# A change to a kernel

A Trainium2 kernel in Tile for eight cores. Each change is traced through the code before it is run; then its result is given, and at the end why.

## The inputs

From the reference program:

~~~python
kernel_name = 'mk_seq_preln_d1_jaxref_r4_bf00db'
~~~

The reference program's inputs, by name, type and shape, before any split over the cores:

~~~text
L0_attn_x: bfloat16 [1, 4096, 256]
L0_attn_rms_w: bfloat16 [256]
L0_attn_W_in: bfloat16 [256, 1024]
L0_attn_conv_w: bfloat16 [512, 1, 4]
L0_attn_conv_b: bfloat16 [512]
L0_attn_W_x: bfloat16 [512, 544]
L0_attn_W_dt: bfloat16 [512, 512]
L0_attn_A_log: bfloat16 [512, 16]
L0_attn_W_out: bfloat16 [512, 256]
L0_ffn_w1: bfloat16 [8, 256, 704]
L0_ffn_w3: bfloat16 [8, 256, 704]
L0_ffn_w2: bfloat16 [8, 704, 256]
~~~

## The kernel

This version passes the check below.

~~~python
import numpy as np
from contextlib import ExitStack
import concourse.tile as tile
from concourse import mybir, bass
from concourse.masks import make_identity
ALU = mybir.AluOpType
AF = mybir.ActivationFunctionType
BF = mybir.dt.bfloat16
F32 = mybir.dt.float32
G8 = [list(range(8))]
EPS = 1e-5
T = 512
H = 256
NS = 8
NCH = 8
def input_shard_spec():
    return {"L0_attn_A_log": (("core_a", "core_b"), "hbm")}
def kernel(tc, ins, outs):
    nc = tc.nc
    x_d = ins["L0_attn_x"]
    out = outs[0]
    tri = np.zeros((8, 8), np.float32)
    for r in range(8):
        tri[r, :r] = 1.0
    tri_d = nc.inline_tensor(tri, name="tri")
    with ExitStack() as st:
        const = st.enter_context(tc.tile_pool(name="const", bufs=1))
        work = st.enter_context(tc.tile_pool(name="work", bufs=2))
        dram = st.enter_context(tc.tile_pool(name="dram", bufs=1, space=bass.MemoryType.DRAM))
        ps_ = st.enter_context(tc.tile_pool(name="psum", bufs=1, space=bass.MemoryType.PSUM))
        big = st.enter_context(tc.tile_pool(name="big", bufs=2))
        sm = st.enter_context(tc.tile_pool(name="sm", bufs=2))
        def psum(tag, dtype=F32, shape=(128, T)):
            return ps_.tile(list(shape), dtype, name="ps_" + tag, tag=tag, bufs=2 if tag in ("A", "bx") else 1)
        fb = [big.tile([128, 4608], BF, name=f"fb{i}", tag="ffw", bufs=4) for i in range(4)]
        xb = big.tile([128, 2048], BF, name="xb", tag="wT")
        gb = [big.tile([128, 2048], BF, name=f"gb{i}", tag="G") for i in range(2)]
        dts = big.tile([128, 8, T], BF, name="dts", tag="ae", bufs=3)
        uTs = big.tile([128, 8, T], BF, name="uTs", tag="ae", bufs=3)
        def carve(buf, off, shape):
            v = buf[:, off:off + int(np.prod(shape))]
            pat = {1: "p a -> p a", 2: "p (a b) -> p a b", 3: "p (a b c) -> p a b c"}[len(shape)]
            return v.rearrange(pat, **dict(zip("abc"[:len(shape)], shape)))
        pid = nc.sync.partition_id()
        x_sb = carve(xb, 0, (4, 256))
        nc.sync.dma_start(out=x_sb.rearrange("i (pb par) d -> i pb (par d)", pb=2),
                          in_=x_d[0, bass.ds(pid * T, T), :].rearrange("(pb i par) d -> i pb (par d)", pb=2, par=2))
        xh_sb = carve(xb, 1024, (256,))
        nc.vector.memset(xh_sb, 0.0)
        nc.sync.dma_start(out=xh_sb[0:3, :], in_=x_d[0, bass.ds((pid + 7) % 8 * T + (T - 3), 3), :])
        def load(eng, t, src):
            eng.dma_start(out=t, in_=src)
            return t
        kp = "(k p) c -> p k c"
        wx = carve(fb[0], 0, (4, 544))
        wx_d = ins["L0_attn_W_x"][:, :].rearrange(kp, p=128)
        load(nc.scalar, wx[:, 0:2], wx_d[:, 0:2])
        alog = load(nc.scalar, const.tile([128, NS], BF, name="alog")[:], ins["L0_attn_A_log"][:, :])
        cw = load(nc.scalar, const.tile([128, 4, 4], BF, name="cw")[:], ins["L0_attn_conv_w"][:, :, :].rearrange("(b p) o k -> p b (o k)", p=128))
        load(nc.scalar, wx[:, 2:4], wx_d[:, 2:4])
        rmsw = load(nc.scalar, const.tile([128, 2], BF, name="rmsw")[:], ins["L0_attn_rms_w"][:].rearrange("(k p) -> p k", p=128))
        cb = load(nc.scalar, const.tile([128, 4], BF, name="cb")[:], ins["L0_attn_conv_b"][:].rearrange("(b p) -> p b", p=128))
        msk = const.tile([128, 8], F32, name="msk")
        nc.sync.dma_start(out=msk[:], in_=tri_d[bass.ds(pid, 1), :].rearrange("a b -> (a b)").partition_broadcast(128))
        wdt = load(nc.sync, carve(fb[0], 2176, (4, 512)), ins["L0_attn_W_dt"][:, :].rearrange(kp, p=128))
        win = load(nc.sync, carve(fb[1], 0, (2, 1024)), ins["L0_attn_W_in"][:, :].rearrange(kp, p=128))
        xF = const.tile([128, 4, 256], BF, name="xF")
        xv = x_d[0].rearrange("(m kk r t) d -> kk r t m d", m=4, kk=2, r=8)
        for kk in range(2):
            nc.sync.dma_start(out=xF[kk * 64:(kk + 1) * 64], in_=xv[kk, bass.ds(pid, 1)].rearrange("a t m d -> (a t) m d"))
        wo = load(nc.sync, const.tile([128, 4, 256], BF, name="wo")[:], ins["L0_attn_W_out"][:, :].rearrange(kp, p=128))
        ident = const.tile([128, 128], BF, name="ident")
        make_identity(nc, ident[:])
        def diag(o, src, n):
            nc.gpsimd.affine_select(o, src.unsqueeze(2).to_broadcast([128, n, 128]), [[0, n], [1, 128]],
                                    ALU.is_equal, 0.0, base=0, channel_multiplier=-1)
        ord_ = st.enter_context(ExitStack())
        ET = mybir.EngineType
        ord_.enter_context(tc.manual_schedule(engines={ET.Activation, ET.DVE, ET.PE, ET.Pool, ET.SP}))
        half = const.tile([128, 4], F32, name="half")
        nc.vector.memset(half[:], -0.5)
        zero = const.tile([128, T], BF, name="zero")
        nc.vector.memset(zero[:], 0.0)
        def keep_warm(n, tag="m"):
            ps = psum(tag)
            for _ in range(n):
                nc.tensor.matmul(ps[:], zero[:, 0:128], zero[:], start=True, stop=True)
        keep_warm(8)
        warm = const.tile([128, 1], F32, name="warm")
        nc.scalar.activation(warm[:], half[:, 0:1], AF.Exp)
        negA = const.tile([128, NS], F32, name="negA")
        nc.scalar.activation(negA[:], alog, AF.Exp)
        nc.scalar.activation(warm[:], half[:, 0:1], AF.Silu)
        def moments(mv, srcs):
            for b, src in enumerate(srcs):
                stt = work.tile([128, 6], F32, name="stt", tag="stt")
                nc.vector.bn_stats(stt[:], src)
                nc.vector.bn_aggr(mv[:, b, :], stt[:])
        def norm_scale(sc, var):
            nc.vector.tensor_scalar(sc, var, 1.0 + EPS, EPS * EPS, ALU.mult, ALU.add)
            nc.gpsimd.tensor_tensor(sc, sc, half[:, 0:sc.shape[1]], ALU.pow)
        wxT = carve(fb[2], 0, (4, T))
        Mx = carve(fb[3], 0, (4, T))
        for i in range(4):
            tp = psum("A" if i % 2 else "bx", BF)
            for k in range(4):
                nc.tensor.transpose(tp[:, k * 128:(k + 1) * 128], wx[:, k, i * 128:(i + 1) * 128], ident[:])
            nc.scalar.copy(wxT[:, i, :], tp[:])
        keep_warm(4)
        def mx(k, eng):
            ps = psum("g" if k % 2 else "o")
            for i in range(4):
                nc.tensor.matmul(ps[:], wxT[:, i, k * 128:(k + 1) * 128], wdt[:, i, :], start=(i == 0), stop=(i == 3))
            eng(Mx[:, k, :], ps[:])
        srcs = [x_sb[:, b, :] for b in range(4)] + [xh_sb]
        mv = const.tile([128, 5, 2], F32, name="mv")
        sc = const.tile([128, 5], F32, name="sc")
        moments(mv[:, 0:2], srcs[0:2])
        norm_scale(sc[:, 0:2], mv[:, 0:2, 1])
        moments(mv[:, 2:5], srcs[2:5])
        norm_scale(sc[:, 2:5], mv[:, 2:5, 1])
        xn = carve(fb[1], 2048, (5, 256))
        def xnorm(b):
            nc.vector.tensor_scalar(xn[:, b, :], srcs[b], mv[:, b, 0:1], sc[:, b:b + 1], ALU.subtract, ALU.mult)
        xnorm(0)
        xnorm(1)
        rwf = const.tile([128, 2], F32, name="rwf")
        nc.vector.tensor_copy(rwf[:], rmsw)
        cwf = const.tile([128, 4, 4], F32, name="cwf")
        nc.vector.tensor_copy(cwf[:], cw)
        cbf = const.tile([128, 4], F32, name="cbf")
        nc.vector.tensor_copy(cbf[:], cb)
        nc.vector.tensor_scalar(negA[:], negA[:], -1.0, None, ALU.mult)
        nc.vector.tensor_tensor(sc[:, 4:5], sc[:, 4:5], msk[:, 0:1], ALU.mult)
        xnorm(2)
        xnorm(3)
        xnorm(4)
        dcw = carve(fb[2], 2048, (12, 128))
        diag(dcw, cw[:, 0:3].rearrange("p b k -> p (b k)"), 12)
        mvF = const.tile([128, 4, 2], F32, name="mvF")
        scF = const.tile([128, 4], F32, name="scF")
        rsF = const.tile([128, 4], F32, name="rsF")
        diagA = const.tile([128, NS, 128], BF, name="diagA")
        diag(diagA[:], negA[:], NS)
        mx(0, nc.scalar.copy)
        mx(1, nc.scalar.copy)
        moments(mvF[:, 0:2], [xF[:, m, :] for m in range(2)])
        xnT = carve(fb[1], 3328, (2, 3 + T))
        xsp = carve(fb[3], 2048, (4, 3 + T))
        xsT = const.tile([128, 4, 2, H], BF, name="xsT")
        for k in range(2):
            tp = psum("m" if k else "y", BF, (128, T + 128))
            for b in range(5):
                nc.tensor.transpose(tp[:, b * 128:(b + 1) * 128], xn[:, b, k * 128:(k + 1) * 128], ident[:])
            o = xnT[:, k, 3:3 + T].rearrange("p (pb i par) -> p pb par i", pb=2, par=2)
            i = tp[:, 0:T].rearrange("p (pb par i) -> p pb par i", pb=2, par=2)
            if k:
                nc.scalar.mul(o, i, rwf[:, k:k + 1])
                nc.scalar.mul(xnT[:, k, 0:3], tp[:, T:T + 3], rwf[:, k:k + 1])
            else:
                nc.vector.tensor_scalar(o, i, rwf[:, k:k + 1], None, ALU.mult)
                nc.vector.tensor_scalar(xnT[:, k, 0:3], tp[:, T:T + 3], rwf[:, k:k + 1], None, ALU.mult)
        mx(2, nc.vector.tensor_copy)
        ph = psum("m", F32, (128, 4, 4))
        for c in range(4):
            for k in range(2):
                nc.tensor.matmul(ph[:, c, 0:3], win[:, k, c * 128:(c + 1) * 128], xnT[:, k, 0:3], start=(k == 0), stop=(k == 1))
        nc.vector.tensor_copy(xsp[:, :, 0:3], ph[:, :, 0:3])
        moments(mvF[:, 2:3], [xF[:, 2, :]])
        for c in (3, 0, 1, 2):
            ps = psum("bx" if c % 2 else "A")
            for k in range(2):
                nc.tensor.matmul(ps[:], win[:, k, c * 128:(c + 1) * 128], xnT[:, k, 3:3 + T], start=(k == 0), stop=(k == 1))
            if c in (3, 1):
                nc.vector.tensor_copy(xsp[:, c, 3:3 + T], ps[:])
            else:
                nc.scalar.copy(xsp[:, c, 3:3 + T], ps[:])
        mx(3, nc.scalar.copy)
        moments(mvF[:, 3:4], [xF[:, 3, :]])
        norm_scale(scF[:], mvF[:, :, 1])
        nc.vector.tensor_scalar(rsF[:], mvF[:, :, 1], EPS, None, ALU.add)
        nc.gpsimd.tensor_tensor(rsF[:], rsF[:], half[:, 0:4], ALU.pow)
        xnF = carve(gb[0], 0, (4, 256))
        xnFT = carve(gb[1], 0, (2, T))
        xln = const.tile([128, 4, 256], BF, name="xln")
        cv = carve(gb[0], 1024, (2, T))
        nc.vector.tensor_scalar(cv[:, 0, :], xsp[:, 3, 0:T], cwf[:, 3, 0:1], None, ALU.mult)
        for k in range(1, 4):
            nc.vector.tensor_scalar(cv[:, 1, :], xsp[:, 3, k:k + T], cwf[:, 3, k:k + 1], None, ALU.mult)
            nc.vector.tensor_tensor(cv[:, 0, :], cv[:, 0, :], cv[:, 1, :], ALU.add)
        def act_silu(c, src):
            nc.scalar.activation(xsT[:, c], src.rearrange("q (p two) -> q two p", two=2), AF.Silu, bias=cbf[:, c:c + 1])
        for m in range(4):
            nc.vector.tensor_scalar(xnF[:, m, :], xF[:, m, :], mvF[:, m, 0:1], scF[:, m:m + 1], ALU.subtract, ALU.mult)
        for c in range(3):
            ps = psum("A" if c % 2 else "bx")
            for k in range(4):
                nc.tensor.matmul(ps[:], dcw[:, c * 4 + k, :], xsp[:, c, k:k + T], start=(k == 0), stop=(k == 3))
            act_silu(c, ps[:])
            if c == 1:
                act_silu(3, cv[:, 0, :])
        BCs = const.tile([128, 8, 64], BF, name="BCs")
        BCr = const.tile([128, 8, 64], BF, name="BCr")
        dtr = const.tile([128, 8, 3, H], BF, name="dtr")
        uTr = const.tile([128, 8, 4, 128], BF, name="uTr")
        psb = psum("m", F32, (128, 4, 32))
        for b in range(4):
            for k in range(4):
                nc.tensor.matmul(psb[:, b, :], xsT[:, k, b % 2, b // 2 * 128:(b // 2 + 1) * 128], wx[:, k, 512:544], start=(k == 0), stop=(k == 3))
        for j in range(2):
            nc.vector.tensor_copy(BCs[:, j, :].rearrange("p (bc b n) -> p bc b n", bc=2, b=4),
                                  psb[:].rearrange("p b (bc j n) -> p j bc b n", bc=2, j=2)[:, j])
        nc.vector.tensor_copy(BCs[:, 2:8, :].rearrange("p (c j) f -> p c (j f)", c=3),
                              BCs[:, 0:2, :].rearrange("p j f -> p (j f)").unsqueeze(1).to_broadcast([128, 3, 128]))
        def dt(c):
            ps = psum("A" if c % 2 else "bx")
            for k in range(4):
                nc.tensor.matmul(ps[:], Mx[:, k, c * 128:(c + 1) * 128], xsT[:, k].rearrange("p a b -> p (a b)"), start=(k == 0), stop=(k == 3))
            nc.scalar.activation(dts[:, 2 * c, :], ps[:], AF.Softplus)
            nc.vector.tensor_copy(dts[:, 2 * c + 1, :], dts[:, 2 * c, :])
            u = us[c] = work.tile([128, 2, H], BF, name="u", tag="u")
            nc.vector.tensor_tensor(u[:].rearrange("p a b -> p (a b)"), dts[:, 2 * c, :], xsT[:, c].rearrange("p a b -> p (a b)"), ALU.mult)
        def u_t(c):
            tp = psum("y" if c % 2 else "m", BF, (128, 4, 128))
            for b in range(4):
                nc.tensor.transpose(tp[:, b, :], us[c][:, b % 2, b // 2 * 128:(b // 2 + 1) * 128], ident[:])
            nc.vector.tensor_copy(uTs[:, 2 * c, :], tp[:].rearrange("p b d -> p (b d)"))
            nc.vector.tensor_copy(uTs[:, 2 * c + 1, :], uTs[:, 2 * c, :])
        resT = const.tile([128, 4, T], BF, name="resT")
        def gate_t(k):
            tp = psum("o" if k else "g", BF)
            for m in range(4):
                nc.tensor.transpose(tp[:, m * 128:(m + 1) * 128], xnF[:, m, k * 128:(k + 1) * 128], ident[:])
            nc.vector.tensor_scalar(xnFT[:, k, :], tp[:], rwf[:, k:k + 1], None, ALU.mult)
        def gate(c):
            ps = psum("o" if c % 2 else "g")
            for k in range(2):
                nc.tensor.matmul(ps[:], win[:, k, 512 + c * 128:512 + (c + 1) * 128], xnFT[:, k, :], start=(k == 0), stop=(k == 1))
            nc.scalar.activation(resT[:, c, :], ps[:], AF.Silu)
        a2a = "R P S F -> S P R F"
        def exchange(o, i):
            with tc.collective(replica_groups=G8, shared_outs=[o], sems=1) as cc:
                inc = cc.remote_dma_broadcast_einops(o, i, remote_sem=cc.sems[0], rearrange=a2a)
                cc.wait_inc(cc.sems[0], inc, acquire=[o])
        us = {}
        exchange(BCr[:], BCs[:])
        for c in range(4):
            dt(c)
        for c in range(4):
            u_t(c)
        exchange(dtr[:, :, 0:2, :].rearrange("p s a h -> p s (a h)"), dts[:])
        exchange(uTr[:].rearrange("p s b d -> p s (b d)"), uTs[:])
        for k in range(2):
            gate_t(k)
        for c in range(4):
            gate(c)
        nc.scalar.activation(warm[:], half[:, 0:1], AF.Exp)
        Ct = const.tile([128, 2, 128], BF, name="Ct")
        ct = const.tile([128, 2, 128], BF, name="ct")
        nc.vector.tensor_copy(Ct[:].rearrange("p pb (s r) -> p pb s r", s=8),
                              BCr[:, :, 32:64].rearrange("p s (pb r) -> p pb s r", pb=2))
        tp = psum("m", BF, (128, 2, 128))
        for pb in range(2):
            nc.tensor.transpose(tp[:, pb, :], Ct[:, pb, :], ident[:])
        nc.vector.tensor_copy(ct[:], tp[:])
        scr = dram.tile([128, H], BF, name="scr")
        nc.sync.dma_start(out=scr[:], in_=ct[:].rearrange("p a b -> p (a b)"))
        BB = const.tile([128, 8, 34], BF, name="BB")
        cbe = const.tile([128, 8, 2, NS], F32, name="cbe")
        cbs = const.tile([128, 8, 2], F32, name="cbs")
        def blocks(o, par):
            return BCr[:, :, o:o + 32].rearrange("p s (pb par n) -> p s pb par n", pb=2, par=2)[:, :, :, par, :]
        nc.vector.tensor_copy(BB[:, :, 0:16].rearrange("p s (pb n) -> p s pb n", pb=2), blocks(0, 1))
        nc.vector.tensor_copy(BB[:, :, 16:32].rearrange("p s (pb n) -> p s pb n", pb=2), blocks(0, 0))
        nc.vector.tensor_tensor(cbe[:], blocks(0, 0), blocks(32, 0), ALU.mult)
        nc.vector.reduce_sum(cbs[:], cbe[:], axis=mybir.AxisListType.X)
        nc.vector.tensor_copy(BB[:, :, 32:34], cbs[:])
        cbcs, dBs, wTs, aes, Gs, bxs, hs, hps, ys_, ysns, yrs, w_, marks = ({} for _ in range(13))
        def load_c(s):
            t = cbcs[s] = big.tile([128, 2, NS, H], BF, name="cbc", tag="cbc")
            for par in range(2):
                nc.sync.dma_start(out=t[:, par].rearrange("p n t -> p (n t)"),
                                  in_=scr[s * 16 + par * 8:s * 16 + par * 8 + 8, :].rearrange("a t -> (a t)").partition_broadcast(128))
        def diag_b(s, part):
            if part == 0:
                dBs[s] = big.tile([128, 34, 128], BF, name="dB", tag="dB")
            a, b = ((0, 16), (16, 34))[part]
            diag(dBs[s][:, a:b], BB[:, s, a:b], b - a)
        load_c(0)
        load_c(1)
        diag_b(0, 0)
        diag_b(0, 1)
        for m in range(4):
            nc.vector.tensor_scalar(xln[:, m, :], xF[:, m, :], mvF[:, m, 0:1], rsF[:, m:m + 1], ALU.subtract, ALU.mult)
        def pair_dt(s):
            nc.vector.tensor_tensor(dtr[:, s, 2, :], dtr[:, s, 0, :], dtr[:, s, 1, :], ALU.add)
        def pair_cut(s):
            nc.vector.memset(dtr[:, s, 2, 0:1], 1e30)
        def odd_decay(s, g):
            if g == 0:
                wTs[s] = big.tile([128, 2, NS, 128], BF, name="wT", tag="wT")
            sl = slice(4 * g, 4 * g + 4)
            for pb in range(2):
                ps = psum("A")
                nc.tensor.matmul(ps[:], dtr[:, s, 1, pb * 128:(pb + 1) * 128], diagA[:, sl, :].rearrange("p a b -> p (a b)"), start=True, stop=True)
                nc.scalar.activation(wTs[s][:, pb, sl, :].rearrange("p a b -> p (a b)"), ps[:], AF.Exp)
        def odd_times_u(s, g):
            t = wTs[s][:, :, 4 * g:4 * g + 4, :]
            nc.vector.tensor_tensor(t, t, uTr[:, s, 0:4:2, :].unsqueeze(2).to_broadcast([128, 2, 4, 128]), ALU.mult)
        def decays(s, g):
            if g == 0:
                aes[s] = big.tile([128, 2, NS, H], BF, name="ae", tag="ae", bufs=3)
                Gs[s] = big.tile([128, NS, H], BF, name="G", tag="G")
            for n in range(4 * g, 4 * g + 4):
                nc.scalar.activation(aes[s][:, :, n, :], dtr[:, s, 0:3:2, :], AF.Exp, scale=negA[:, n:n + 1])
            sl = slice(4 * g, 4 * g + 4)
            nc.gpsimd.tensor_tensor(Gs[s][:, sl, :], aes[s][:, 0, sl, :], cbcs[s][:, 0, sl, :], ALU.mult)
        def bx(s, g):
            n0 = 2 * g
            t = bxs[s, g] = psum("bx", F32, (128, 2, H))
            for pb in range(2):
                nc.tensor.matmul(t[:, :, pb * 128:(pb + 1) * 128], uTr[:, s, pb * 2 + 1, :], dBs[s][:, pb * 8 + n0:pb * 8 + n0 + 2, :], start=(pb == 0), stop=False, skip_group_check=True)
            for pb in range(2):
                for j in range(2):
                    nc.tensor.matmul(t[:, j, pb * 128:(pb + 1) * 128], wTs[s][:, pb, n0 + j, :], dBs[s][:, 16 + pb * 8 + n0 + j, :], start=False, stop=(s == 0 and pb == 1 and j == 1), skip_group_check=True)
            if s:
                nc.tensor.matmul(t[:, :, 0], ident[:], a0h[s][:, n0:n0 + 2], start=False, stop=True, skip_group_check=True)
        a0h = {}
        a0 = const.tile([128, NCH, NS], F32, name="a0")
        dt0 = const.tile([128, NCH], F32, name="dt0")
        def first_decays():
            nc.vector.tensor_tensor(dt0[:], dtr[:, :, 0, 0], dtr[:, :, 1, 0], ALU.add)
            nc.vector.tensor_tensor(a0[:], dt0[:].unsqueeze(2).to_broadcast([128, NCH, NS]), negA[:].unsqueeze(1).to_broadcast([128, NCH, NS]), ALU.mult)
        def carry(s, gg):
            sl = slice(4 * gg, 4 * gg + 4)
            if gg == 0:
                a0h[s] = work.tile([128, NS], BF, name="a0h", tag="a0h")
            nc.vector.tensor_tensor(a0h[s][:, sl], a0[:, s, sl], hs[s - 1, gg][:, :, H - 1], ALU.mult)
        def scans(s, g):
            gg, n0 = g // 2, 2 * g
            if g % 2 == 0:
                hs[s, gg] = sm.tile([128, 4, H], BF, name="h", tag=f"h{gg}")
            h = hs[s, gg]
            k = g % 2 * 2
            marks[s, g] = nc.vector.tensor_tensor_scan(h[:, k:k + 2, :].rearrange("p n t -> p (n t)"), aes[s][:, 1, n0:n0 + 2, :].rearrange("p n t -> p (n t)"),
                                                   bxs[s, g][:].rearrange("p n t -> p (n t)"), 0.0, ALU.mult, ALU.add)
        def times_c(s, gg):
            sl = slice(4 * gg, 4 * gg + 4)
            hc = sm.tile([128, 4, H], BF, name="hc", tag="hc")
            gh = sm.tile([128, 4, H], BF, name="gh", tag="gh")
            h = hs[s, gg]
            nc.vector.tensor_tensor(hc[:], h[:], cbcs[s][:, 1, sl, :], ALU.mult)
            nc.vector.tensor_tensor(gh[:, :, 1:H], h[:, :, 0:H - 1], Gs[s][:, sl, 1:H], ALU.mult)
            if s:
                nc.vector.tensor_tensor(gh[:, :, 0], hs[s - 1, gg][:, :, H - 1], Gs[s][:, sl, 0], ALU.mult)
            else:
                nc.vector.memset(gh[:, :, 0:1], 0.0)
            hps[s, gg] = hc, gh
        def y_acc(s, gg):
            if gg == 0:
                y = ys_[s] = psum("y", F32, (128, 2, H))
                for pb in range(2):
                    nc.tensor.matmul(y[:, 0, pb * 128:(pb + 1) * 128], uTr[:, s, pb * 2, :], dBs[s][:, 32 + pb, :], start=(pb == 0), stop=False, skip_group_check=True)
            y = ys_[s]
            hc, gh = hps[s, gg]
            for par, o in ((1, hc), (0, gh)):
                for j in range(4):
                    nc.tensor.matmul(y[:, par, :], ident[:], o[:, j, :], start=False, stop=(gg == 1 and j == 3), skip_group_check=True)
        def y_out(s):
            ysns[s] = sm.tile([128, 8, 32, 2], BF, name="ysn", tag="ysn")
            nc.scalar.copy(ysns[s][:], ys_[s][:].rearrange("p par (r i) -> p r i par", r=8))
        def y_send(s):
            yr = yrs[s] = sm.tile([128, 8, 64], BF, name="yr", tag="yr", bufs=3)
            with tc.collective(replica_groups=G8, shared_outs=[yr[:]], sems=1) as cc:
                inc = cc.remote_dma_broadcast_einops(yr[:], ysns[s][:].rearrange("p r i a -> p r (i a)"), remote_sem=cc.sems[0], rearrange=a2a)
                cc.wait_inc(cc.sems[0], inc, acquire=[yr[:]])
        def load_ffn(e, after):
            t = big.tile([128, 4608], BF, name="ffw", tag="ffw", bufs=4)
            w1, w3, w2 = carve(t, 0, (2, 704)), carve(t, 1408, (2, 704)), carve(t, 2816, (6, 256))
            w_[e] = t, w2
            for o, i in ((w1, ins["L0_ffn_w1"][e].rearrange("(k p) f -> p k f", p=128)),
                         (w3, ins["L0_ffn_w3"][e].rearrange("(k p) f -> p k f", p=128)),
                         (w2[:, 0:5, :], ins["L0_ffn_w2"][e, 0:640, :].rearrange("(k p) f -> p k f", p=128)),
                         (w2[0:64, 5, :], ins["L0_ffn_w2"][e, 640:704, :])):
                d = nc.sync.dma_start(out=o, in_=i)
                tc.add_manual_dep(d.ins, after.ins.name, mybir.DependencyInfo(mybir.DependencyClass.Sync, mybir.DependencyReason.DATA), reason="behind the exchange")
        F = {"oo": psum("o", F32, (128, 2, 256))}
        def geo(u):
            m, kks = u
            return m, kks, 64 * len(kks), slice(kks[0] * 64, kks[-1] * 64 + 64)
        def ffn_in(u):
            m, kks, n, ts = geo(u)
            ys = sm.tile([128, 4, len(kks), 64], BF, name="ys", tag="ys", bufs=1)
            yz = sm.tile([128, 4, n], BF, name="yz", tag="yz", bufs=1)
            for i, kk in enumerate(kks):
                yv = yrs.pop(2 * m + kk)[:].rearrange("p (c j) t -> p j c t", j=2)
                nc.vector.tensor_tensor(ys[:, :, i, :], yv[:, 0], yv[:, 1], ALU.add)
            nc.vector.tensor_tensor(yz[:], ys[:].rearrange("p c k t -> p c (k t)"), resT[:, :, m * 128 + ts.start:m * 128 + ts.stop], ALU.mult)
            pso = F["o", u] = psum("bx", F32, (128, 256))[0:n] if m == 3 else F["oo"][:, m % 2, :]
            nc.tensor.matmul(pso, ident[:, ts], xF[:, m, :], start=True, stop=False, skip_group_check=True)
            nc.tensor.matmul(pso, ident[:, ts], xln[:, m, :], start=False, stop=False, skip_group_check=True)
            for c in range(4):
                nc.tensor.matmul(pso, yz[:, c, :], wo[:, c, :], start=False, stop=(c == 3), skip_group_check=True)
        def ffn_norm(u):
            m, kks, n, ts = geo(u)
            mv2 = F["mv", u] = work.tile([128, 1, 2], F32, name="mv2", tag="mv2")[0:n]
            rs2 = F["rs", u] = work.tile([128, 1], F32, name="rs2", tag="rs2")[0:n]
            stt = work.tile([128, 6], F32, name="stt2", tag="stt2")[0:n]
            nc.vector.bn_stats(stt, F["o", u])
            nc.vector.bn_aggr(mv2[:, 0, :], stt)
            nc.vector.tensor_scalar(rs2, mv2[:, :, 1], EPS, None, ALU.add)
            nc.gpsimd.tensor_tensor(rs2, rs2, half[0:n, 0:1], ALU.pow)
        def ffn_norm2(u):
            m, kks, n, ts = geo(u)
            nb = work.tile([128, 1], F32, name="nb", tag="nb")[0:n]
            nc.vector.tensor_scalar(nb, F["mv", u][:, 0, 0:1], F["rs", u], -1.0, ALU.mult, ALU.mult)
            xf = sm.tile([128, 256], BF, name="xf", tag="xf", bufs=1)[0:n]
            nc.scalar.activation(xf, F["o", u], AF.Identity, bias=nb, scale=F["rs", u])
            tp = psum("m", BF, (128, 2, n))
            for k in range(2):
                nc.tensor.transpose(tp[:, k, :], xf[:, k * 128:(k + 1) * 128], ident[0:n, 0:n])
            F["x", u] = sm.tile([128, 2, n], BF, name="xfT", tag="xfT", bufs=1)
            nc.scalar.copy(F["x", u][:], tp[:])
        def ffn_up(u, f0, f1, tags=("g", "m")):
            m, kks, n, ts = geo(u)
            x = F["x", u]
            gp, up = (psum(t, F32, (128, f1 - f0, n)) for t in tags)
            for i, ps in ((0, gp), (1, up)):
                for f in range(f0, f1):
                    for a, kk in enumerate(kks):
                        c = slice(a * 64, a * 64 + 64)
                        for k in range(2):
                            o = i * 1408 + k * 704 + f * 128
                            nc.tensor.matmul(ps[:, f - f0, c], w_[2 * m + kk][0][:, o:o + 128], x[:, k, c], start=(k == 0), stop=(k == 1))
            th = sm.tile([128, f1 - f0, n], F32, name="th", tag="th")
            nc.scalar.activation(th[:], gp[:], AF.Tanh, scale=0.5)
            F["u", u, f0] = gp, up, th
        def ffn_down(u, f0, f1):
            m, kks, n, ts = geo(u)
            gp, up, th = F["u", u, f0]
            sg = sm.tile([128, f1 - f0, n], BF, name="sg", tag="sg")
            hT = sm.tile([128, f1 - f0, n], BF, name="hT", tag="hT")
            nc.vector.scalar_tensor_tensor(sg[:], th[:], 1.0, gp[:], ALU.add, ALU.mult)
            nc.vector.scalar_tensor_tensor(hT[:], up[:], 0.5, sg[:], ALU.mult, ALU.mult)
            for f in range(f0, f1):
                kr = 64 if f == 5 else 128
                for a, kk in enumerate(kks):
                    c = slice(a * 64, a * 64 + 64)
                    nc.tensor.matmul(F["o", u][c, :], hT[0:kr, f - f0, c], w_[2 * m + kk][1][0:kr, f, :], start=False, stop=(f == 5), skip_group_check=True)
        def ffn_out(u):
            m, kks, n, ts = geo(u)
            osb = sm.tile([128, 256], BF, name="osb", tag="osb")[0:n]
            oall = sm.tile([128, 8, 256], BF, name="oall", tag="oall", bufs=1)[0:n]
            nc.scalar.copy(osb, F["o", u])
            with tc.collective(replica_groups=G8, shared_outs=[oall], sems=1, stream="out") as cc:
                inc = cc.remote_dma_broadcast_einops(oall, osb, remote_sem=cc.sems[0], repeat="R p f -> S p R f")
                cc.wait_inc(cc.sems[0], inc, acquire=[oall])
            for a, kk in enumerate(kks):
                t0 = (2 * m + kk) * T
                nc.sync.dma_start(out=out[0, t0:t0 + T, :].rearrange("(r t) d -> t r d", r=8), in_=oall[a * 64:(a + 1) * 64])
        pair = (0, 1)
        pair_dt(0)
        odd_decay(0, 0)
        first_decays()
        pair_cut(0)
        odd_times_u(0, 0)
        diag_b(1, 0)
        decays(0, 0)
        bx(0, 0)
        bx(0, 1)
        odd_decay(0, 1)
        pair_dt(1)
        decays(0, 1)
        nc.scalar.activation(a0[:], a0[:], AF.Exp)
        for g in range(2):
            odd_decay(1, g)
        for s in range(NCH):
            nx = s + 1 < NCH
            u_in = (s // 2 - 1, pair) if s >= 2 and s % 2 == 0 else None
            u_mid = (s // 2 - 1, pair) if s >= 3 and s % 2 == 1 else None
            if s:
                y_out(s - 1)
                y_send(s - 1)
            if s >= 4 and s % 2 == 0:
                ffn_out((s // 2 - 2, pair))
            if nx:
                diag_b(s + 1, 1)
            scans(s, 0)
            if s == 0:
                odd_times_u(0, 1)
            if nx:
                pair_cut(s + 1)
            bx(s, 2)
            if u_mid:
                ffn_norm(u_mid)
            if nx:
                decays(s + 1, 0)
            scans(s, 1)
            bx(s, 3)
            for e in {6: (5, 6), 7: (7,)}.get(s, (s - 1,) if s else ()):
                load_ffn(e, marks[s, 1])
            if nx:
                odd_times_u(s + 1, 0)
            if u_mid:
                ffn_norm2(u_mid)
            times_c(s, 0)
            if u_mid:
                ffn_up(u_mid, 0, 3)
            y_acc(s, 0)
            if nx:
                carry(s + 1, 0)
                decays(s + 1, 1)
            scans(s, 2)
            if nx:
                odd_times_u(s + 1, 1)
                if u_mid:
                    ffn_down(u_mid, 0, 3)
                    ffn_up(u_mid, 3, 6)
            elif u_mid:
                ffn_up(u_mid, 3, 6, ("A", "A"))
            scans(s, 3)
            if nx:
                bx(s + 1, 0)
                bx(s + 1, 1)
            if s + 2 < NCH:
                odd_decay(s + 2, 0)
                odd_decay(s + 2, 1)
            times_c(s, 1)
            y_acc(s, 1)
            if nx:
                carry(s + 1, 1)
            if s + 2 < NCH:
                load_c(s + 2)
                diag_b(s + 2, 0)
                pair_dt(s + 2)
            if u_mid and nx:
                ffn_down(u_mid, 3, 6)
            if u_in:
                ffn_in(u_in)
        y_out(7)
        y_send(7)
        u2, ua, ub = (2, pair), (3, (0,)), (3, (1,))
        ffn_in(ua)
        ffn_norm(ua)
        ffn_down(u2, 0, 3)
        ffn_down(u2, 3, 6)
        ffn_out(u2)
        ffn_norm2(ua)
        ffn_up(ua, 0, 6)
        ffn_in(ub)
        ffn_norm(ub)
        ffn_down(ua, 0, 6)
        ffn_norm2(ub)
        ffn_out(ua)
        ffn_up(ub, 0, 6)
        ffn_down(ub, 0, 6)
        ffn_out(ub)
        ord_.close()
~~~

## The check

Each version is built for the chip and then run in the instruction-level simulator with its race detector on. The run must end, and the outputs must be finite and agree with the reference within bounds. A version can fail by a data race, a semaphore race, a deadlock, NaN or inf, wrong values, a read of memory that it has not written, or a refusal by the build. The simulator fills memory that was never written with NaN and refuses most reads of bytes that still belong to an earlier tile. Tile gives a tile its slot at its first write; tiles of one tag take their slots in the order in which the code first writes them, while other ready work may be reordered; a deadlock over slots is found when the kernel is built.

## Change 1, to the kernel above

~~~diff
--- before.py
+++ after.py
@@ -14,7 +14,7 @@
 NS = 8
 NCH = 8
 def input_shard_spec():
-    return {"L0_attn_A_log": (("core_a", "core_b"), "hbm")}
+    return {"L0_attn_A_log": (("core_a", "core_b"), "hbm"), "L0_attn_W_dt": (None, ("core_a", "core_b"))}
 def kernel(tc, ins, outs):
     nc = tc.nc
     x_d = ins["L0_attn_x"]
@@ -58,12 +58,12 @@
         alog = load(nc.scalar, const.tile([128, NS], BF, name="alog")[:], ins["L0_attn_A_log"][:, :])
         cw = load(nc.scalar, const.tile([128, 4, 4], BF, name="cw")[:], ins["L0_attn_conv_w"][:, :, :].rearrange("(b p) o k -> p b (o k)", p=128))
         load(nc.scalar, wx[:, 2:4], wx_d[:, 2:4])
-        rmsw = load(nc.scalar, const.tile([128, 2], BF, name="rmsw")[:], ins["L0_attn_rms_w"][:].rearrange("(k p) -> p k", p=128))
-        cb = load(nc.scalar, const.tile([128, 4], BF, name="cb")[:], ins["L0_attn_conv_b"][:].rearrange("(b p) -> p b", p=128))
         msk = const.tile([128, 8], F32, name="msk")
         nc.sync.dma_start(out=msk[:], in_=tri_d[bass.ds(pid, 1), :].rearrange("a b -> (a b)").partition_broadcast(128))
-        wdt = load(nc.sync, carve(fb[0], 2176, (4, 512)), ins["L0_attn_W_dt"][:, :].rearrange(kp, p=128))
+        rmsw = load(nc.sync, const.tile([128, 2], BF, name="rmsw")[:], ins["L0_attn_rms_w"][:].rearrange("(k p) -> p k", p=128))
+        wdt = load(nc.sync, carve(fb[0], 2176, (4, 128)), ins["L0_attn_W_dt"][:, :].rearrange(kp, p=128))
         win = load(nc.sync, carve(fb[1], 0, (2, 1024)), ins["L0_attn_W_in"][:, :].rearrange(kp, p=128))
+        cb = load(nc.sync, const.tile([128, 4], BF, name="cb")[:], ins["L0_attn_conv_b"][:].rearrange("(b p) -> p b", p=128))
         xF = const.tile([128, 4, 256], BF, name="xF")
         xv = x_d[0].rearrange("(m kk r t) d -> kk r t m d", m=4, kk=2, r=8)
         for kk in range(2):
@@ -100,18 +100,22 @@
             nc.vector.tensor_scalar(sc, var, 1.0 + EPS, EPS * EPS, ALU.mult, ALU.add)
             nc.gpsimd.tensor_tensor(sc, sc, half[:, 0:sc.shape[1]], ALU.pow)
         wxT = carve(fb[2], 0, (4, T))
-        Mx = carve(fb[3], 0, (4, T))
+        Mxs = carve(fb[0], 2688, (4, 128))
+        Mx = carve(fb[3], 0, (8, 512))
         for i in range(4):
             tp = psum("A" if i % 2 else "bx", BF)
             for k in range(4):
                 nc.tensor.transpose(tp[:, k * 128:(k + 1) * 128], wx[:, k, i * 128:(i + 1) * 128], ident[:])
             nc.scalar.copy(wxT[:, i, :], tp[:])
-        keep_warm(4)
-        def mx(k, eng):
-            ps = psum("g" if k % 2 else "o")
+        ps = psum("g", F32, (128, 4, 128))
+        for k in range(4):
             for i in range(4):
-                nc.tensor.matmul(ps[:], wxT[:, i, k * 128:(k + 1) * 128], wdt[:, i, :], start=(i == 0), stop=(i == 3))
-            eng(Mx[:, k, :], ps[:])
+                nc.tensor.matmul(ps[:, k, :], wxT[:, i, k * 128:(k + 1) * 128], wdt[:, i, :], start=(i == 0), stop=(i == 3))
+        nc.scalar.copy(Mxs, ps[:])
+        with tc.collective(replica_groups=G8, shared_outs=[Mx], sems=1) as cc:
+            inc = cc.remote_dma_broadcast_einops(Mx, Mxs.rearrange("p k c -> p (k c)"), remote_sem=cc.sems[0], repeat="R p f -> S p R f")
+            cc.wait_inc(cc.sems[0], inc, acquire=[Mx])
+        Mxv = Mx.rearrange("p r (k c) -> p r k c", k=4)
         srcs = [x_sb[:, b, :] for b in range(4)] + [xh_sb]
         mv = const.tile([128, 5, 2], F32, name="mv")
         sc = const.tile([128, 5], F32, name="sc")
@@ -135,18 +139,16 @@
         xnorm(2)
         xnorm(3)
         xnorm(4)
-        dcw = carve(fb[2], 2048, (12, 128))
+        dcw = carve(fb[2], 2064, (12, 128))
         diag(dcw, cw[:, 0:3].rearrange("p b k -> p (b k)"), 12)
         mvF = const.tile([128, 4, 2], F32, name="mvF")
         scF = const.tile([128, 4], F32, name="scF")
         rsF = const.tile([128, 4], F32, name="rsF")
         diagA = const.tile([128, NS, 128], BF, name="diagA")
         diag(diagA[:], negA[:], NS)
-        mx(0, nc.scalar.copy)
-        mx(1, nc.scalar.copy)
         moments(mvF[:, 0:2], [xF[:, m, :] for m in range(2)])
         xnT = carve(fb[1], 3328, (2, 3 + T))
-        xsp = carve(fb[3], 2048, (4, 3 + T))
+        xsp = carve(fb[2], 0, (4, 3 + T))
         xsT = const.tile([128, 4, 2, H], BF, name="xsT")
         for k in range(2):
             tp = psum("m" if k else "y", BF, (128, T + 128))
@@ -160,7 +162,6 @@
             else:
                 nc.vector.tensor_scalar(o, i, rwf[:, k:k + 1], None, ALU.mult)
                 nc.vector.tensor_scalar(xnT[:, k, 0:3], tp[:, T:T + 3], rwf[:, k:k + 1], None, ALU.mult)
-        mx(2, nc.vector.tensor_copy)
         ph = psum("m", F32, (128, 4, 4))
         for c in range(4):
             for k in range(2):
@@ -171,15 +172,10 @@
             ps = psum("bx" if c % 2 else "A")
             for k in range(2):
                 nc.tensor.matmul(ps[:], win[:, k, c * 128:(c + 1) * 128], xnT[:, k, 3:3 + T], start=(k == 0), stop=(k == 1))
-            if c in (3, 1):
+            if c == 3:
                 nc.vector.tensor_copy(xsp[:, c, 3:3 + T], ps[:])
             else:
                 nc.scalar.copy(xsp[:, c, 3:3 + T], ps[:])
-        mx(3, nc.scalar.copy)
-        moments(mvF[:, 3:4], [xF[:, 3, :]])
-        norm_scale(scF[:], mvF[:, :, 1])
-        nc.vector.tensor_scalar(rsF[:], mvF[:, :, 1], EPS, None, ALU.add)
-        nc.gpsimd.tensor_tensor(rsF[:], rsF[:], half[:, 0:4], ALU.pow)
         xnF = carve(gb[0], 0, (4, 256))
         xnFT = carve(gb[1], 0, (2, T))
         xln = const.tile([128, 4, 256], BF, name="xln")
@@ -188,10 +184,12 @@
         for k in range(1, 4):
             nc.vector.tensor_scalar(cv[:, 1, :], xsp[:, 3, k:k + T], cwf[:, 3, k:k + 1], None, ALU.mult)
             nc.vector.tensor_tensor(cv[:, 0, :], cv[:, 0, :], cv[:, 1, :], ALU.add)
+        moments(mvF[:, 3:4], [xF[:, 3, :]])
+        norm_scale(scF[:], mvF[:, :, 1])
+        nc.vector.tensor_scalar(rsF[:], mvF[:, :, 1], EPS, None, ALU.add)
+        nc.gpsimd.tensor_tensor(rsF[:], rsF[:], half[:, 0:4], ALU.pow)
         def act_silu(c, src):
             nc.scalar.activation(xsT[:, c], src.rearrange("q (p two) -> q two p", two=2), AF.Silu, bias=cbf[:, c:c + 1])
-        for m in range(4):
-            nc.vector.tensor_scalar(xnF[:, m, :], xF[:, m, :], mvF[:, m, 0:1], scF[:, m:m + 1], ALU.subtract, ALU.mult)
         for c in range(3):
             ps = psum("A" if c % 2 else "bx")
             for k in range(4):
@@ -215,7 +213,7 @@
         def dt(c):
             ps = psum("A" if c % 2 else "bx")
             for k in range(4):
-                nc.tensor.matmul(ps[:], Mx[:, k, c * 128:(c + 1) * 128], xsT[:, k].rearrange("p a b -> p (a b)"), start=(k == 0), stop=(k == 3))
+                nc.tensor.matmul(ps[:], Mxv[:, 2 * c, k, :], xsT[:, k].rearrange("p a b -> p (a b)"), start=(k == 0), stop=(k == 3))
             nc.scalar.activation(dts[:, 2 * c, :], ps[:], AF.Softplus)
             nc.vector.tensor_copy(dts[:, 2 * c + 1, :], dts[:, 2 * c, :])
             u = us[c] = work.tile([128, 2, H], BF, name="u", tag="u")
@@ -225,7 +223,7 @@
             for b in range(4):
                 nc.tensor.transpose(tp[:, b, :], us[c][:, b % 2, b // 2 * 128:(b // 2 + 1) * 128], ident[:])
             nc.vector.tensor_copy(uTs[:, 2 * c, :], tp[:].rearrange("p b d -> p (b d)"))
-            nc.vector.tensor_copy(uTs[:, 2 * c + 1, :], uTs[:, 2 * c, :])
+            nc.gpsimd.tensor_copy(uTs[:, 2 * c + 1, :], uTs[:, 2 * c, :])
         resT = const.tile([128, 4, T], BF, name="resT")
         def gate_t(k):
             tp = psum("o" if k else "g", BF)
@@ -233,7 +231,7 @@
                 nc.tensor.transpose(tp[:, m * 128:(m + 1) * 128], xnF[:, m, k * 128:(k + 1) * 128], ident[:])
             nc.vector.tensor_scalar(xnFT[:, k, :], tp[:], rwf[:, k:k + 1], None, ALU.mult)
         def gate(c):
-            ps = psum("o" if c % 2 else "g")
+            ps = psum("A" if c % 2 else "bx")
             for k in range(2):
                 nc.tensor.matmul(ps[:], win[:, k, 512 + c * 128:512 + (c + 1) * 128], xnFT[:, k, :], start=(k == 0), stop=(k == 1))
             nc.scalar.activation(resT[:, c, :], ps[:], AF.Silu)
@@ -244,17 +242,12 @@
                 cc.wait_inc(cc.sems[0], inc, acquire=[o])
         us = {}
         exchange(BCr[:], BCs[:])
-        for c in range(4):
-            dt(c)
-        for c in range(4):
-            u_t(c)
-        exchange(dtr[:, :, 0:2, :].rearrange("p s a h -> p s (a h)"), dts[:])
-        exchange(uTr[:].rearrange("p s b d -> p s (b d)"), uTs[:])
-        for k in range(2):
-            gate_t(k)
-        for c in range(4):
-            gate(c)
-        nc.scalar.activation(warm[:], half[:, 0:1], AF.Exp)
+        dt(0)
+        for m in range(4):
+            nc.vector.tensor_scalar(xnF[:, m, :], xF[:, m, :], mvF[:, m, 0:1], scF[:, m:m + 1], ALU.subtract, ALU.mult)
+        dt(1)
+        dt(2)
+        dt(3)
         Ct = const.tile([128, 2, 128], BF, name="Ct")
         ct = const.tile([128, 2, 128], BF, name="ct")
         nc.vector.tensor_copy(Ct[:].rearrange("p pb (s r) -> p pb s r", s=8),
@@ -262,9 +255,23 @@
         tp = psum("m", BF, (128, 2, 128))
         for pb in range(2):
             nc.tensor.transpose(tp[:, pb, :], Ct[:, pb, :], ident[:])
+        for k in range(2):
+            gate_t(k)
+        dtr_in = dtr[:, :, 0:2, :].rearrange("p s a h -> p s (a h)")
+        uTr_in = uTr[:].rearrange("p s b d -> p s (b d)")
+        with tc.collective(replica_groups=G8, shared_outs=[dtr_in, uTr_in], sems=2) as cc:
+            inc = cc.remote_dma_broadcast_einops(dtr_in, dts[:], remote_sem=cc.sems[0], rearrange=a2a)
+            for c in range(4):
+                u_t(c)
+            inc2 = cc.remote_dma_broadcast_einops(uTr_in, uTs[:], remote_sem=cc.sems[1], rearrange=a2a)
+            cc.wait_inc(cc.sems[0], inc, acquire=[dtr_in])
+            cc.wait_inc(cc.sems[1], inc2, acquire=[uTr_in])
         nc.vector.tensor_copy(ct[:], tp[:])
         scr = dram.tile([128, H], BF, name="scr")
         nc.sync.dma_start(out=scr[:], in_=ct[:].rearrange("p a b -> p (a b)"))
+        for c in range(4):
+            gate(c)
+        nc.scalar.activation(warm[:], half[:, 0:1], AF.Exp)
         BB = const.tile([128, 8, 34], BF, name="BB")
         cbe = const.tile([128, 8, 2, NS], F32, name="cbe")
         cbs = const.tile([128, 8, 2], F32, name="cbs")
@@ -491,20 +498,19 @@
             if nx:
                 pair_cut(s + 1)
             bx(s, 2)
+            if nx:
+                decays(s + 1, 0)
+            scans(s, 1)
             if u_mid:
                 ffn_norm(u_mid)
-            if nx:
-                decays(s + 1, 0)
-            scans(s, 1)
             bx(s, 3)
             for e in {6: (5, 6), 7: (7,)}.get(s, (s - 1,) if s else ()):
                 load_ffn(e, marks[s, 1])
             if nx:
                 odd_times_u(s + 1, 0)
+            times_c(s, 0)
             if u_mid:
                 ffn_norm2(u_mid)
-            times_c(s, 0)
-            if u_mid:
                 ffn_up(u_mid, 0, 3)
             y_acc(s, 0)
             if nx:
~~~

### Trace

1. Hunks in order.
 - Shard spec: `L0_attn_W_dt` becomes split on columns over `core_a`, `core_b`.
 - Loads: `rmsw` and `cb` move to sync; `wdt` shrinks to (4, 128) in `fb[0]`.
 - `Mx`: one PSUM tile on tag "g", a copy to `Mxs` in `fb[0]`, and a broadcast into `Mx` (8, 512) in `fb[3]`. `mx` and `keep_warm(4)` are gone.
 - `dcw` moves to offset 2064 and `xsp` to offset 0, both in `fb[2]`.
 - The copy choice narrows to `c == 3`; the statistics of block 3 and the `xnF` loop change place.
 - `dt` reads `Mxv[:, 2 * c, k, :]`. The second copy in `u_t` goes to gpsimd. `gate` uses tags A and bx.
 - The middle is reordered: `dt(0..3)`, `Ct` and its transposes, `gate_t`, a two-semaphore collective with `u_t` inside, then the `ct` copy, `scr`, and `gate`.
 - In the chunk loop, `ffn_norm` moves after `scans(s, 1)` and `ffn_norm2` after `times_c(s, 0)`.

2. Does the shard shape match? `alog` is [128, 8] under `(("core_a", "core_b"), "hbm")`, so the pair of axes divides its rows into blocks of 128 and `hbm` divides its columns. `W_dt` was 512 columns wide; if that pair gives four blocks, each is 128 wide, which is what `wdt` (4, 128) expects. The duplicate `dts[:, 2 * c + 1, :]` already sends block c to ranks 2c and 2c+1, so reading rank 2c's product for block c agrees. The mapping from axes to rank is in unprinted lines, but the existing exchange uses the same one.

3. Offsets. `wx` takes 4·544 = 2176 elements, `wdt` 2176 to 2688, `Mxs` 2688 to 3200, inside 4608. `Mx` takes 4096 of `fb[3]`. `xsp` takes 4·515 = 2060, and `dcw` runs 2064 to 3600. These are disjoint where they are live together. `xsp` does overlay `wxT` (0 to 2048). The readers of `wxT` are the 16 matmuls into the "g" tile, issued before the first `xsp` write, and Tile tracks that write-after-read within one tile.

4. The new PSUM tile `ps` of (128, 4, 128) F32 is 2048 bytes, one bank. Each k sets `start` at i = 0, which clears the written bits of the whole bank. The four groups run one after another, and group k has stopped before group k+1 starts, so cleared bits harm nothing. As the Trainium skill's PSUM page says, `first_mm` clears bits, not data. `nc.scalar.copy(Mxs, ps[:])` then reads intact sums.

5. The `Mx` broadcast has the form of `ffn_out`: [128, 512] into [128, 8, 512] with `repeat="R p f -> S p R f"`. Its input needs PE, ACT and `ident`, none of which waits on Pool work that comes later in the code, so the wait can delay `norm_scale` without closing a cycle. `gpsimd.tensor_copy` of `uTs` is SBUF to SBUF, so no PSUM operand reaches GpSimd.

6. Now the middle, with slots. `manual_schedule` names Activation, DVE, PE, Pool and SP, so each engine is taken to follow code order. Tag "u" is in `work`, whose `bufs` is 2. `dt` creates `us[0]` to `us[3]`. `us[2]` therefore needs the slot of `us[0]`, whose last reader is `u_t(0)`'s transposes on PE.

 In the code before the change, PE order was `dt` 0 to 3, then `u_t(0)`. The matmuls of `dt(2)` and `dt(3)` need A and bx slots that ACT frees without DVE's u product, and `u_t(0)` wrote a free "m". PE reached those transposes while DVE stood at `us[2]`, and then DVE continued. The arrangement rested on nothing between `dt(3)` and `u_t(0)` on PE needing later DVE work.

7. Does anything stand there now? PE order after the change is `dt` 0 to 3, `nc.tensor.transpose(tp[:, pb, :], Ct[:, pb, :], ident[:])`, `gate_t(0)`, `gate_t(1)`, `u_t(0)`. The `Ct` transposes read what `nc.vector.tensor_copy(Ct[:]...` writes. DVE order is:
 - `dt(0)`: `dts` copy, `us[0]`;
 - four `xnF` operations;
 - `dt(1)`: copy, `us[1]`;
 - `dt(2)`: copy, `us[2]`, which waits for `u_t(0)`'s transposes;
 - `dt(3)`;
 - the `Ct` copy.

 So DVE at `us[2]` waits for PE's `u_t(0)`. PE stands before it at the `Ct` transposes, and those wait for the DVE `Ct` copy behind `us[2]`. The cycle closes.

8. Is there a second one? The `Ct` transposes write `tp = psum("m", ...)`, and `psum` gives "m" `bufs` of 1. Its reader, `nc.vector.tensor_copy(ct[:], tp[:])`, now comes after the collective. Inside the collective, `u_t(0)` takes `psum("y" if c % 2 else "m", ...)`, which for c = 0 is "m". Its transposes must wait for the `ct` copy. On DVE that copy lies behind `u_t(0)`'s own `uTs[:, 0, :]` copy, which reads those transposes. The `tp` names inside `gate_t` and `u_t` are locals, so the outer `tp` is still the `Ct` tile. This cycle stands even if tag "u" had four slots.

9. Could reordering release either? Tiles of tag "m" are first written in code order, so `u_t(0)` cannot take the bank ahead of the `Ct` tile. Only DVE running the `Ct` copy ahead of `us[2]` and the `ct` copy ahead of `u_t(0)`'s copy would do, and DVE is in the manual schedule. The last chunk's `("A", "A")` choice, made because `ffn_down` there comes later, fits an author who relies on code order.

10. The remaining places. `gate` on A and bx: ACT frees each slot with its Silu, and the next A or bx users come later. `gate_t` uses "g" and "o", both free by then. `F["oo"]` is first written after `gate_t(1)` is read. In the loop, `ffn_norm2` after `times_c` still precedes `ffn_up`, and `ffn_norm` still precedes `ffn_norm2`.

11. Weighing: shapes, offsets and values close as far as the printed lines go. Two slot cycles between PE and DVE, one on tag "u" and one on the single "m" bank, hold on every schedule that keeps engine order. Slot cycles are found while the kernel is built, ahead of any numeric result. The forecast is a deadlock.

Verdict before the run: it deadlocks (chance of passing: 4 in 100).

### Result

The version deadlocked.

~~~text
concourse.bass_interp.DeadlockException: Deadlock detected!
Tile u_400 (needed by I-401, InstTensorTensor from kernel.py::220) is waiting for a slot of tag 'u' (without tag= or offset=, a tile's tag is its name) of pool 'work' (bufs=2); all of that tag's slots are held by u_378, u_391.
If the tiles on a line above must be live at the same time, raise bufs= for their tag or give some of them another tag.
Core 0, ins I-408, InstTensorCopy from kernel.py::218 deadlocked waiting for instruction I-401, InstTensorTensor from kernel.py::220 to start in instruction I-408
Core 0, ins I-410, InstTensorTensor from kernel.py::220 deadlocked waiting for instruction I-401, InstTensorTensor from kernel.py::220 to start in instruction I-410
Core 0, ins I-410, InstTensorTensor from kernel.py::220 deadlocked waiting for instruction I-408, InstTensorCopy from kernel.py::218 to start in instruction I-410
Core 0, ins I-413, InstTensorCopy from kernel.py::253 deadlocked waiting for instruction I-410, InstTensorTensor from kernel.py::220 to start in instruction I-413
Core 0, ins I-415, InstMatmult from kernel.py::257 deadlocked waiting for instruction I-413, InstTensorCopy from kernel.py::253 to complete in instruction I-415
Core 0, ins I-416, InstMatmult from kernel.py::257 deadlocked waiting for instruction I-413, InstTensorCopy from kernel.py::253 to complete in instruction I-416
Core 0, ins I-416, InstMatmult from kernel.py::257 deadlocked waiting for instruction I-415, InstMatmult from kernel.py::257 to start in instruction I-416
Core 0, ins I-418, InstMatmult from kernel.py::231 deadlocked waiting for instruction I-416, InstMatmult from kernel.py::257 to start in instruction I-418
Core 0, ins I-419, InstMatmult from kernel.py::231 deadlocked waiting for instruction I-418, InstMatmult from kernel.py::231 to start in instruction I-419
Core 0, ins I-420, InstMatmult from kernel.py::231 deadlocked waiting for instruction I-418, InstMatmult from
~~~

## Trying a fix

Steps 6 and 7 found it: u_400 at line 220 wants a slot held by u_378 and u_391, while line 257's transposes wait for I-413. The message is cut after I-420. Four "u" slots break that cycle; the `ct` copy before `u_t(0)` breaks step 8's hidden "m" cycle.

~~~diff
--- before.py
+++ after.py
@@ -217,5 +217,5 @@
             nc.scalar.activation(dts[:, 2 * c, :], ps[:], AF.Softplus)
             nc.vector.tensor_copy(dts[:, 2 * c + 1, :], dts[:, 2 * c, :])
-            u = us[c] = work.tile([128, 2, H], BF, name="u", tag="u")
+            u = us[c] = work.tile([128, 2, H], BF, name="u", tag="u", bufs=4)
             nc.vector.tensor_tensor(u[:].rearrange("p a b -> p (a b)"), dts[:, 2 * c, :], xsT[:, c].rearrange("p a b -> p (a b)"), ALU.mult)
         def u_t(c):
@@ -258,4 +258,5 @@
         for k in range(2):
             gate_t(k)
+        nc.vector.tensor_copy(ct[:], tp[:])
         dtr_in = dtr[:, :, 0:2, :].rearrange("p s a h -> p s (a h)")
         uTr_in = uTr[:].rearrange("p s b d -> p s (b d)")
@@ -267,5 +268,4 @@
             cc.wait_inc(cc.sems[0], inc, acquire=[dtr_in])
             cc.wait_inc(cc.sems[1], inc2, acquire=[uTr_in])
-        nc.vector.tensor_copy(ct[:], tp[:])
         scr = dram.tile([128, H], BF, name="scr")
         nc.sync.dma_start(out=scr[:], in_=ct[:].rearrange("p a b -> p (a b)"))
~~~

All four u products can now exist before the first `u_t`, and DVE can free the "m" bank without waiting for PE's `u_t(0)`. The extra slots cost 2 KiB per partition; the counted tiles come to about 189 KiB before that, under the usable 208 KiB. What remains is risk that the deadlock hid: the two-semaphore collective with compute inside, the `Mx` broadcast and the sharded `W_dt`. None shows a fault in the printed lines, so a pass is likely. Chance of passing: 80 in 100.

The patched version passed the check.

The run confirms that the two edits together pass the check; it was not run on a chip. The patch cures the fault. It gives up 2 KiB per partition and the change's place for the `ct` copy, which on DVE now precedes the `u_t` copies. Neither edit was run alone, so the run does not show that each is needed. Placing `u_t(0)` and `u_t(1)` before the `Ct` transposes would be another place to mend the "u" cycle.

## Why change 1 failed

A write that needs a rotating slot must not stand, on its engine, ahead of work that the slot's last reader waits for on another engine. This follows from `bufs=2` together with `manual_schedule`. Before the change `u_t(0)` came straight after `dt(3)` on PE, with nothing queued behind `us[2]` needed first.

The single "m" bank obeys the same rule: its reader must come before the work that waits for the bank's next writer.

On a chip. The build stops while the instructions are being ordered, so no program exists and nothing reaches a chip.

The trace in hindsight. Steps 6 and 7 decided it. Step 8's second cycle was real in the code, though the printed part of the message does not name it; the patched version removes both.

Step 5's "the wait can delay `norm_scale`" does not hold for the wait of `cc.wait_inc`, which by default holds no engine, and `norm_scale` never touches `Mx`; the broadcast's own wait for its input, ahead of `norm_scale` on Pool, can delay it.

Step 2 rested on an unprinted axis mapping, which the patched version's pass supports. The deadlock settles step 9's doubt about reordering for the "u" slots.

To carry over. When a change moves instructions between the code that fills a tag's slots and the code that frees them, under `manual_schedule`, list each engine's order and check that the freeing instruction waits on nothing queued behind the write that needs the slot.
